# A change to a kernel

A Trainium2 kernel in raw Bass for eight cores. Each change is traced through the code before it is run; then its result is given, and at the end why.

## The inputs

From the reference program:

~~~python
kernel_name = 'mk_vit_tower_cls_d4_tok_img1024_r4_60f518'
~~~

The reference program's inputs, by name, type and shape, before any split over the cores:

~~~text
x: float32 [4, 5, 128, 128]
cls_tok: float32 [1, 1, 256]
L0_tok_W: float32 [320, 256]
L0_tok_gamma: float32 [256]
L0_attn_WQ: float32 [1024, 256]
L0_attn_bQ: float32 [1024]
L0_attn_WK: float32 [1024, 256]
L0_attn_bK: float32 [1024]
L0_attn_WV: float32 [1024, 256]
L0_attn_bV: float32 [1024]
L0_attn_WO: float32 [256, 1024]
L0_attn_bO: float32 [256]
L0_attn_Wg: float32 [1024, 256]
L0_attn_bg: float32 [1024]
L0_attn_alpha_logit: float32 [16, 64]
L0_attn_ln_gamma: float32 [256]
L0_attn_ln_beta: float32 [256]
L0_ffn_w1_shared: float32 [256, 1024]
L0_ffn_w2_shared: float32 [1024, 256]
L0_ffn_w1_routed: float32 [8, 256, 1024]
L0_ffn_w2_routed: float32 [8, 1024, 256]
L0_ffn_w_router: float32 [256, 8]
L1_attn_W_qkv: float32 [3072, 256]
L1_attn_b_qkv: float32 [3072]
L1_attn_W_o: float32 [256, 1024]
L1_attn_b_o: float32 [256]
L1_ffn_Wg: float32 [16, 256]
L1_ffn_W1: float32 [16, 256, 256]
L1_ffn_b1: float32 [16, 256]
L1_ffn_W2: float32 [16, 256, 256]
L1_ffn_b2: float32 [16, 256]
L1_ffn_W3: float32 [16, 256, 256]
L1_ffn_b3: float32 [16, 256]
L2_attn_Wq: float32 [256, 256]
L2_attn_Wk: float32 [256, 256]
L2_attn_Wv: float32 [256, 256]
L2_ffn_classifier_weight: float32 [40, 256]
L2_ffn_e_score_correction_bias: float32 [40]
L2_ffn_gate_up_proj: float32 [40, 256, 256]
L2_ffn_down_proj: float32 [32, 256, 128]
L3_attn_W_in: float32 [256, 1024]
L3_attn_W_delta: float32 [512, 512]
L3_attn_b_delta: float32 [512]
L3_attn_W_B: float32 [512, 16]
L3_attn_W_C: float32 [512, 16]
L3_attn_A_log: float32 [512, 16]
L3_attn_D_param: float32 [512]
L3_attn_W_out: float32 [512, 256]
L3_ffn_gate_w: float32 [8, 256]
L3_ffn_gate_b: float32 [8]
L3_ffn_w1: float32 [8, 1024, 256]
L3_ffn_b1: float32 [8, 1024]
L3_ffn_w2: float32 [8, 256, 1024]
L3_ffn_b2: float32 [8, 256]
~~~

## The kernel

This version passes the check below. Parts that the changes do not touch are left out, as marked.

~~~python
from contextlib import ExitStack
import numpy as np
import concourse.bass as bass
from concourse import mybir
P = 128
D = 256
C = D // P
CORES = 8
B = 4
N = 257
T = N + 1
OWN = 130
PRE = N - OWN
# ... lines 14 to 18 left out
SCW = SC0 + SC1
EMIN, EMAX = -8, 128
NEXP = EMAX - EMIN + 1
BIG = 1e30
H4 = 4
QUADS = 4
HP = 8
A0_W = 4 * C * P + D + 4 + P
# ... lines 27 to 33 stand in the diff
        self.experts, self.rows, self.top, self.width = experts, rows, top, width
        self.ahead, self.lag = ahead, lag
        self.up_load, self.dn_load = up_load, dn_load
        mats = 2 if gated else 1
        self.groups = mt * mats // 2
        self.up_w, self.dn_w = mats * C * mt * P, mt * D
        self.dn_parts = 1 if gated else self.groups
        self.halves = 2 if width > OWN and not gated else 1
        self.piece = width // self.halves + width // self.halves % 2
        self.spread = 0 if gated else T
        self.bank_slots = 4 if width <= OWN else 2
# ... lines 45 to 48 left out
        dn = [(u + self.lag, f"{self.name}_dn", u // self.dn_load, self.dn_load * self.dn_w) for u in range(0, self.units, self.dn_load)]
        return [x[1:] for x in sorted(up + dn, key=lambda x: x[0])]
FFNS = [Ffn("f0", 9, 8, False, 8, 9, 2, T, 1, 0, 1, 1), Ffn("f1", 16, 2, True, 16, 16, 4, T, 3, 4, 2, 4),
        Ffn("f2", 32, 1, True, 40, 33, 6, T, 5, 8, 4, 8), Ffn("f3", 8, 8, False, 8, 8, 1, OWN, 1, 0, 1, 1)]
def columns(*parts):
    at, table = 0, {}
    for n, w in parts:
        table[n] = (at, at + w)
# ... lines 57 to 63 stand in the diff
LOADS = [("a0", n, A0_W) for n in range(HP)] + FFNS[0].loads()
LOADS += [("a1", n, A1_W) for n in range(HP)] + FFNS[1].loads()
LOADS += [("a2", n, A2_W) for n in range(QUADS)] + FFNS[2].loads()
LOADS += [("a3_in", 0, 2048), ("a3_delta", 0, 2048), ("a3_bcout", 0, 128 + 1024)] + FFNS[3].loads()
PLACE = {(what, which): k for k, (what, which, _) in enumerate(LOADS)}
WR_AT, WR_W = {}, 0
for _f in FFNS:
# ... lines 71 to 74 left out
def build(nc, dram, out):
# ... lines 76 to 82 left out
    with ctx:
# ... lines 84 to 86 left out
        def sem(name):
            if name not in sems:
                assert len(sems) < 157, sorted(sems)
                sems[name] = ctx.enter_context(nc.semaphore(name))
            return sems[name]
        HT = sb("HT", [P, C, T])
        HO = sb("HO", [P, C, OWN])
# ... lines 94 to 113 left out
            def take(self, name, *shape, dtype=f32, rows=P):
                t = nc.alloc_sbuf_tensor_at(name, [P] + list(shape), dtype, offset=region + 4 * self.at)
                self.at += (int(np.prod(shape)) + 7) // 8 * 8
                assert region + 4 * self.at <= nc.sbuf_usable_end, (name, self.at)
                return t[tuple([slice(0, rows)] + [slice(None)] * len(shape))]
        ps = ctx.enter_context(nc.psum_tensor("ps", [P, 8, BANK], f32))
        def const(name):
            a, b = CONSTS[name]
            return consts[:, a:b]
        def vec(name):
            a, b = VECS[name]
            return vecs[:, a:b]
        ident, mean_mat = const("ident"), const("mean")
        def spread(col, w):
            return col.unsqueeze(2).broadcast_to([col.shape[0], col.shape[1], w])
        def over(row, n):
            return row.unsqueeze(1).broadcast_to([row.shape[0], n, row.shape[1]])
# ... lines 131 to 133 left out
        def loaded(eng, what, which=0):
            k = PLACE[what, which]
            eng.wait_ge(sem(f"ring{k % RING}"), 16 * (k // RING + 1))
        def parts(w):
            return [slice(0, w // 2), slice(w // 2, w)] if w > OWN else [slice(0, w)]
        def keep_clock(pe, n, x=ident, bank=7):
            for _ in range(n):
                pe.matmul(ps[:, bank, 0:P], x, x, start=True, stop=True)
        class Norm:
# ... lines 143 to 165 left out
            def act(self, act):
# ... lines 167 to 175 left out
                for i, c in self.parts:
                    act.wait_ge(sem("ln_var"), self.n + i)
                    act.activation(SQ[:, 0, c], ps[:, 2 + i, 0:c.stop - c.start], ACT.Ln, bias=eps).then_inc(sem("ln_log"), 1)
                for i, c in self.parts:
                    act.wait_ge(sem("ln_log"), self.n + i)
                    act.activation(SQ[:, 1, c], SQ[:, 0, c], ACT.Exp, scale=-0.5).then_inc(sem("ln_rstd"), 1)
            def dve(self, dve):
                if self.centred:
                    for i, c in self.parts:
                        dve.wait_ge(sem("ln_mean"), self.nc + i)
                        dve.tensor_tensor(XC[:, :, c], self.src[:, :, c], over(ps[:, i, 0:c.stop - c.start], C), ALU.subtract).then_inc(sem("ln_cent"), 1)
                x = XC if self.centred else self.src
                for i, c in self.parts:
                    dve.wait_ge(sem("ln_rstd"), self.n + i)
                    rstd = SQ[:, 1, c]
                    if self.gamma is None:
                        last = dve.tensor_tensor(self.dst[:, :, c], x[:, :, c], over(rstd, C), ALU.mult)
                    else:
                        for k in range(C):
                            last = dve.scalar_tensor_tensor(self.dst[:, k, c], x[:, k, c], self.gamma[:, k:k + 1], rstd, ALU.mult, ALU.mult)
# ... lines 196 to 211 left out
        ar = Arena(floor)
# ... lines 213 to 241 left out
        tok_norm = Norm(HT, HT, (sem("tok_h"), 3), gamma=vec("tok_gamma"))
# ... lines 243 to 247 left out
        ar = Arena(floor)
# ... lines 249 to 265 left out
        def a0_pe(pe):
# ... lines 267 to 294 left out
            def scores(n, heads=range(2)):
                pe.wait_ge(sem("a0_prep"), n + 1)
                pe.wait_ge(sem("a0_prepg"), n + 1)
                for h in heads:
                    rows = slice(64 * h, 64 * h + 64)
# ... lines 300 to 312 left out
                    block(0, P, SC0 + P, k128[rows, 1, :], q0[n % 2][rows, 2 * P:N]).then_inc(sem("pair_s"), 1)
            def mix(n):
# ... lines 315 to 318 left out
                pe.matmul(ps[:, 3, 0:1], const("headones"), lastp[:, n % 2:n % 2 + 1], start=True, stop=True).then_inc(sem("a0_last"), 1)
# ... lines 320 to 325 left out
            def output(n):
                if n == HP - 1:
                    keep_clock(pe, 4)
                pe.wait_ge(sem("pair_og"), n + 1)
                for d in range(C):
                    mm = pe.matmul(ps[:, 3 + 3 * d, 0:N], raw("a0", n)[:, 1024 + d * P:1024 + (d + 1) * P], og0, start=True, stop=True)
                mm.then_inc(sem("pair_y"), 1)
# ... lines 333 to 345 left out
        def decay_act(act):
            act.wait_ge(sem("a0_lg"), 2)
            act.activation(lga[:, 1, :], lga[:, 0, :], ACT.Exp).then_inc(sem("a0_lga"), 1)
            act.wait_ge(sem("a0_lga"), 1)
            act.activation(lga[:, 2, :], lga[:, 1, :], ACT.Ln, bias=1.0).then_inc(sem("a0_lga"), 1)
# ... lines 351 to 353 left out
        def powers(act, pairs):
            for m in pairs:
                act.activation(powt[:, m, :], const("expo"), ACT.Exp, scale=lga[:, 3, m:m + 1])
                act.activation(powr[:, m, :], const("expo_r"), ACT.Exp, scale=lga[:, 3, m:m + 1]).then_inc(sem("a0_pow"), 1)
        def decay_dve(dve):
            dve.tensor_scalar(lga[:, 0, :], vec("alpha"), -1.0, None, ALU.mult).then_inc(sem("a0_lg"), 1)
# ... lines 360 to 371 left out
            dve.tensor_copy(hider[:, :], const("hide"))
# ... lines 373 to 400 left out
        def a0_dve(dve):
# ... lines 402 to 448 left out
            def add(n):
                dve.wait_ge(sem("pair_y"), n + 1)
                for d in range(C):
                    ins = dve.tensor_tensor(HT[:, d, 0:N], HT[:, d, 0:N], ps[:, 3 + 3 * d, 0:N], ALU.add)
# ... lines 453 to 484 left out
        class Layer:
# ... lines 486 to 502 left out
            def sem(self, n):
                return sem(f"ff_{n}")
            def total(self, n):
                f, p = self.f, self.p
                every, plain, split = f.units * f.groups, not f.gated, f.split
                return {"xs": len(parts(f.width)) * split, "xsh": len(parts(f.width)) * split, "wuhi": every * split, "wu": every * split, "wdhi": f.units * f.dn_parts * split, "wd": f.units * f.dn_parts * split,
                        "hps": every, "spread": f.rows * f.gated, "sig": every, "raw": every * f.gated, "raws": f.units * f.gated, "cwb": f.rows,
                        "hi": (f.units if f.gated else every) * split, "hid": (f.units if f.gated else every) * split, "out": f.units, "taken": f.units * plain,
                        "added": f.units if plain else 1, "logits": 1, "cw": 1, "cwps": 1, "cwt": 2,
                        "shifted": p in ("f0", "f2"), "prob": p != "f3", "zero": 2 * (p == "f2")}[n]
# ... lines 513 to 546 left out
            def hidden(self, pe, u, g):
# ... lines 548 to 553 left out
                for i in range(2):
                    a, m = (i, g) if f.gated else (0, 2 * g + i)
                    for k in range(C):
                        col = ((a * C + k) * f.mt + m) * P
# ... lines 558 to 628 left out
            def top(self, dve, k, e, v, r):
                st, s = self.step, 8 - k
                dve.wait_ge(sem("route_preset"), self.presets_done)
                for j in range(self.nt):
                    ins = dve.max(self.top8[:, j, :], v[:, j, 0:e + s])
                yield from st(dve, ins)
                yield from st(dve, dve.tensor_copy(self.top8[:, :, k:8], v[:, :, e:e + s]))
                for j in range(self.nt):
                    ins = dve.match_replace(r[:, j, 0:e + s], self.top8[:, j, :], v[:, j, 0:e + s], 3e38)
# ... lines 638 to 651 left out
            def route_dve(self, dve):
# ... lines 653 to 655 left out
                scale = spread(red[:, 2, :], e)
# ... lines 657 to 664 left out
                if self.p == "f0":
# ... lines 666 to 670 left out
                    last = dve.tensor_tensor(x[:, :, 1:e + 1], x[:, :, 1:e + 1], scale, ALU.mult)
                if self.p == "f1":
# ... lines 673 to 681 left out
                    last = dve.scalar_tensor_tensor(x[:, :, 0:e], x[:, :, 0:e], 2.5, scale, ALU.mult, ALU.mult)
# ... lines 683 to 696 left out
            def turned(self, dve):
                f, half = self.f, self.f.width // self.f.halves
                self.wait(dve, "cwps", 1)
                rows = ps[0:f.rows, f.route_bank + 1, 0:f.width]
                if self.p == "f1":
                    dve.tensor_copy(self.cwt, rows)
                rows = rows.rearrange("p (i t) -> p i t", i=f.halves)
# ... lines 704 to 707 left out
        class Gated(Layer):
# ... lines 709 to 745 left out
                            self.spread_out(pe, v, 6 + v % 2).then_inc(self.sem("spread"), 1)
# ... lines 747 to 749 left out
            def output(self, pe, o):
                f, w = self.f, self.f.width
                self.wait(pe, "wd", o + 1)
                self.wait(pe, "hid", o + 1)
                if self.p == "f1" and o == 0:
                    for d in range(C):
                        pe.matmul(ps[:, 4 + d, 0:w], vec("f1_b2")[0:16, d * P:(d + 1) * P], self.cwt, start=True, stop=False)
                fresh, final = o == 0 and self.p != "f1", o == f.units - 1
                for d in range(C):
                    for m in range(f.mt):
                        mm = split3(pe, ps[:, 4 + d, 0:w], [x[:, m * D + d * P:m * D + (d + 1) * P] for x in self.wd[o % 4]],
                                    [x[:, m, :] for x in self.hid[o % 3]], fresh and m == 0, final and m == f.mt - 1)
                mm.then_inc(self.sem("out"), 1)
# ... lines 763 to 790 left out
            def dve(self, dve):
# ... lines 792 to 794 left out
                for s in self.steps_range():
# ... lines 796 to 800 left out
                    for g in range(f.groups):
                        if s < f.units:
                            G = s * f.groups + g
# ... lines 804 to 806 left out
                            if self.p == "f1":
                                ins = dve.scalar_tensor_tensor(q, x, vec("f1_b3")[:, s * f.mt + g:s * f.mt + g + 1], self.sig[G % 2], ALU.add, ALU.mult)
                            else:
                                ins = dve.tensor_tensor(q, x, self.sig[G % 2], ALU.mult)
# ... lines 811 to 841 left out
        class Plain(Layer):
# ... lines 843 to 853 left out
            def bank(self, G, i):
# ... lines 855 to 865 left out
            def pe(self, pe):
# ... lines 867 to 869 left out
                def unit_hidden(u):
                    for g in range(f.groups):
                        G = u * f.groups + g
# ... lines 873 to 876 left out
                def outputs(u):
                    bank = self.out_bank(u)
# ... lines 879 to 887 left out
                    for d in range(C):
                        for m in range(f.mt):
                            col, first, last = m * D + d * P, m == 0, m == f.mt - 1
                            out = ps[:, bank + d, 0:w]
                            if d == 0 and m % 2 == 0:
                                G = u * f.groups + m // 2 + 1
# ... lines 894 to 912 left out
            def act(self, act):
# ... lines 914 to 919 left out
                for u in range(f.units):
                    for g in range(f.groups):
                        G = u * f.groups + g
# ... lines 923 to 932 left out
                        else:
                            self.wait(act, "out", u - 1)
                            for i in range(2):
                                m = 2 * g + i
                                ins = act.activation(self.hid[u % 2][0][:, m, :], self.bank(G, i), ACT.Relu,
                                                     bias=vec("f3_b1")[:, u * f.mt + m:u * f.mt + m + 1])
# ... lines 939 to 945 left out
            def dve(self, dve):
# ... lines 947 to 949 left out
                def scale(u):
# ... lines 951 to 955 left out
                    if self.p == "f3":
                        for d in range(C):
                            ins = dve.scalar_tensor_tensor(o[:, d, :], x[:, d, :], vec("f3_b2")[:, u * C + d:u * C + d + 1], k, ALU.add, ALU.mult)
                    else:
                        ins = dve.tensor_tensor(o, x, over(k, C), ALU.mult)
                    ins.then_inc(self.sem("taken"), 1)
                for u in range(f.units):
# ... lines 963 to 966 left out
                    for g in range(f.groups):
                        G = u * f.groups + g
# ... lines 969 to 1003 left out
        ar = Arena(attn)
# ... lines 1005 to 1013 left out
        def a1_pe(pe):
# ... lines 1015 to 1036 left out
            def scores(n):
                pe.wait_ge(sem("pair_qk"), HP + n + 1)
                for h in range(2):
                    rows = slice(64 * h, 64 * h + 64)
# ... lines 1041 to 1055 left out
            def output(n):
                if n == HP - 1:
                    keep_clock(pe, 4)
                pe.wait_ge(sem("pair_og"), HP + n + 1)
                for d in range(C):
                    mm = pe.matmul(ps[:, 3 + 3 * d, 0:N], raw("a1", n)[:, 768 + d * P:768 + (d + 1) * P], og1, start=True, stop=True)
                mm.then_inc(sem("pair_y"), 1)
# ... lines 1063 to 1083 left out
            def take(n):
                w = raw("a1", n)
                act.wait_ge(sem("a1_proj"), n + 1)
                act.activation(q1[n % 2], ps[:, 0, 0:N], ACT.Identity, bias=w[:, 1024:1025])
                act.activation(k1[n % 2], ps[:, 1, 0:N], ACT.Identity, bias=w[:, 1025:1026]).then_inc(sem("pair_qk"), 1)
# ... lines 1089 to 1108 left out
        def a1_dve(dve):
# ... lines 1110 to 1131 left out
            def hide(n):
# ... lines 1133 to 1137 left out
            def values(n):
# ... lines 1139 to 1142 left out
                for h in range(2):
                    c = slice(64 * h, 64 * h + 64)
                    ins = dve.tensor_tensor(vs1[:, :, c], vt1[n % 2][:, :, c], spread(rs1[:, h, :], 64), ALU.mult)
                ins.then_inc(sem("a1_vs"), 1)
            def take(n):
                dve.wait_ge(sem("pair_o"), HP + n + 1)
                dve.tensor_copy(og1[:, 0:N - 1], ps[:, 6, 0:N - 1])
                dve.tensor_tensor(og1[:, N - 1:N], ps[:, 6, N - 1:N], vl1[:, n % 2:n % 2 + 1], ALU.add).then_inc(sem("pair_og"), 1)
            def add(n):
                dve.wait_ge(sem("pair_y"), HP + n + 1)
                for d in range(C):
                    ins = dve.tensor_tensor(HT[:, d, 0:N], HT[:, d, 0:N], ps[:, 3 + 3 * d, 0:N], ALU.add)
                ins.then_inc(sem("pair_added"), 1)
# ... lines 1156 to 1175 left out
        ar = Arena(floor)
# ... lines 1177 to 1194 left out
        def a2_pe(pe):
# ... lines 1196 to 1208 left out
            def values(j):
# ... lines 1210 to 1216 left out
                pe.transpose(ps[0:HEADS, b, 2 * P:3 * P], vl2[j], ident).then_inc(sem("a2_vt"), 1)
# ... lines 1218 to 1227 left out
            def turn(n):
# ... lines 1229 to 1239 left out
                pe.transpose(ps[0:HEADS, 2, i * P:(i + 1) * P], z2[:, j, i, :], ident).then_inc(sem("a2_t"), 1)
# ... lines 1241 to 1250 left out
            def output(j):
                c = j % 2
                pe.wait_ge(sem("a2_os"), j + 1)
                pe.matmul(ps[64 * c:64 * c + 64, 3, 0:N], const("unpad")[:, 0:64], os2, start=True, stop=True).then_inc(sem("a2_y"), 1)
# ... lines 1255 to 1268 left out
            pe.wait_ge(sem("a2_vsb"), QUADS)
# ... lines 1270 to 1294 left out
        def a2_act(act):
            n2.act(act)
            def projected(j):
# ... lines 1298 to 1302 left out
                act.copy(v2[j], ps[:, b + 2, 0:N]).then_inc(sem("a2_v"), 1)
# ... lines 1304 to 1326 left out
            act.activation(pl2, ps[0:HEADS, 3, 0:N], ACT.Exp, bias=ml2[:, 0:1], accum_out=ml2[:, 2:3]).then_inc(sem("a2_el"), 1)
# ... lines 1328 to 1333 left out
        def a2_dve(dve):
# ... lines 1335 to 1350 left out
            def normalise(n):
# ... lines 1352 to 1355 left out
                for p, h in pairs:
                    dve.wait_ge(sem("a2_r"), 2 * n + p + 1)
                    dve.tensor_tensor(pr2[i][:, h, :], pr2[i][:, h, :], spread(rs2[:, i, h], N), ALU.mult).then_inc(sem("a2_p"), 1)
# ... lines 1359 to 1366 left out
            def take(n):
                j, i = n // 2, n % 2
                dve.wait_ge(sem("a2_t"), n + 1)
                if j >= 2:
                    dve.wait_ge(sem("a2_o"), j - 1)
                if i == 0 and n:
                    last_column(j)
                dve.tensor_copy(pk2[j % 2][:, i * P:(i + 1) * P], ps[0:HEADS, 2, i * P:(i + 1) * P]).then_inc(sem("a2_g"), 1)
# ... lines 1375 to 1377 left out
            def add(j):
# ... lines 1379 to 1381 left out
                dve.tensor_tensor(h, h, ps[r, 3, 0:N], ALU.add).then_inc(sem("a2_taken"), 1)
# ... lines 1383 to 1413 left out
            for n in range(2, HALVES):
                if n % 2 and n >= 3:
                    heads_out((n - 3) // 2)
                if n % 2 == 0 and n >= 4:
                    add((n - 4) // 2)
# ... lines 1419 to 1426 left out
                    f2.low_up(dve, A2_SPARE[n - 1], 0)
            add(QUADS - 2)
            take(HALVES - 1)
            heads_out(QUADS - 1)
            add(QUADS - 1)
        h_a2 = (sem("a2_taken"), QUADS)
        f2 = Gated(FFNS[2], HT, h_a2)
# ... lines 1434 to 1457 stand in the diff
            loaded(pe, "a3_in")
            for m in range(KT):
# ... lines 1460 to 1552 stand in the diff
            dve.tensor_copy(XN[:, :, 0:OWN], XP[:, :, 0:OWN]).then_inc(sem("a3_xp"), 1)
            first = const("first").bitcast(u32).rearrange("p (c t) -> p c t", t=OWN)
            dve.wait_ge(sem("a3_xp"), 1)
            dve.copy_predicated(XP[:, :, own], first, XN[:, :, 0:OWN]).then_inc(sem("a3_xp"), 1)
            dve.tensor_copy(HO[:, :, :], HT[:, :, own]).then_inc(sem("a3_ho"), 1)
            dve.wait_ge(sem("a3_ho"), 1)
# ... lines 1559 to 1630 stand in the diff
            what, u, _ = LOADS[k]
            return {"a0": (sem("pair_y"), u + 1), "a1": (sem("pair_y"), HP + u + 1), "a2": (sem("a2_proj"), 2 * u + 2),
# ... lines 1633 to 1639 stand in the diff
            return dram["w_" + what][u]
        block = ctx.enter_context(nc.Block())
        @block.sync
        def _(sp):
            tok_load(sp)
            for k, (_, _, words) in enumerate(LOADS):
                if k >= RING:
# ... lines 1647 to 1649 left out
            sp.dma_start(out.rearrange("(c p) t -> p c t", p=P), HO[:, :, :]).then_inc(sem("stored"), 16)
# ... lines 1651 to 1696 left out
def constants(core):
    out = np.zeros((P, CONST_W), np.float32)
    r = np.arange(P)
    def put(name, v):
        a, b = CONSTS[name]
        out[:, a:b] = v
    put("ident", np.eye(P))
    put("mean", 1.0 / D)
    put("headones", r[:, None] // 64 == r[None, :] // 64)
    put("expo", np.arange(EMIN, EMAX + 1)[None])
    put("expo_r", np.arange(EMAX, EMIN - 1, -1)[None])
    seen = np.concatenate([np.arange(N)[None] >= r[:, None], np.arange(P, N)[None] >= r[:, None] + P], 1)
    put("causal", seen)
    put("hide", np.where(seen[:, 0:P], 0.0, -BIG))
    un = np.zeros((P, 2, 64))
    for p in range(P):
        if p % 32 < 16:
            un[p, :, 16 * (p // 32) + p % 32] = 1
    put("unpad", un.reshape(P, -1))
# ... lines 1716 to 1721 stand in the diff
    return np.ascontiguousarray(a.reshape((-1, P) + a.shape[1:]).swapaxes(0, 1))
def pack(*parts):
    return np.concatenate([np.asarray(p, np.float32).reshape(P, -1) for p in parts], 1)
def in_loads(n, units):
    return np.stack([pack(*units[k:k + n]) for k in range(0, len(units), n)])
def layouts(i):
    i = {k: np.asarray(v) for k, v in i.items()}
    a = {}
    x = i["x"].reshape(B, 5, 16, 8, 16, 8).transpose(0, 2, 4, 1, 3, 5).reshape(B, D, PF)
    patches = [by_part(np.concatenate([x[b].T, np.zeros((3 * P - PF, D), np.float32)])) for b in range(B)]
    a["wtok"] = by_part(np.concatenate([i["L0_tok_W"], np.zeros((3 * P - PF, D), np.float32)]))
    def col(v):
        return by_part(v.reshape(-1))
    b2 = np.zeros((P, D), np.float32)
    b2[0:16] = i["L1_ffn_b2"]
    a["vecs"] = pack(col(i["cls_tok"]), col(i["L0_tok_gamma"]), col(i["L0_attn_ln_gamma"]), col(i["L0_attn_ln_beta"]),
                     col(i["L0_attn_bO"]), col(i["L1_attn_b_o"]), col(i["L0_attn_alpha_logit"]), col(i["L3_attn_b_delta"]),
# ... lines 1739 to 1742 left out
    for m in range(HP):
        rows = slice(m * P, (m + 1) * P)
# ... lines 1745 to 1750 left out
    for m in range(HP):
        rows = slice(m * P, (m + 1) * P)
# ... lines 1753 to 1783 left out
    for core in range(CORES):
# ... lines 1785 to 1792 left out
~~~

## The check

Each version is built for the chip and then run in the instruction-level simulator with its race detector on. The run must end, and the outputs must be finite and agree with the reference within bounds. A version can fail by a data race, a semaphore race, a deadlock, NaN or inf, wrong values, a read of memory that it has not written, or a refusal by the build. The simulator fills memory that was never written with NaN and refuses most reads of bytes that still belong to an earlier tile. The race detector takes semaphore waits and drains, with what follows from them, as order. Queue order serves between TensorE's matmuls and transposes, except in the row-tile case below; on another engine it does not order a compute instruction's write after an earlier compute instruction's read, whatever the distance. It also counts as data races, when nothing orders them, two engines on one PSUM bank and 32-partition quadrant, reads included; two matmuls from different row tiles of one tiling mode into one bank and quadrant; and two Pool instructions in which different Q7 cores both read or both write the same 16 partitions, the cores being counted from each operand's start partition. A wait on an engine's compute instruction covers its earlier compute instructions. Most reads of SBUF or PSUM bytes last written under another tensor's name are refused, padding included.

## Change 1, to the kernel above

~~~diff
--- before.py
+++ after.py
@@ -27,7 +27,6 @@
 A1_W = 3 * C * P + D + 3 + P
 A2_W = 3 * C * P
 DI, NS, KT = 512, 16, 4
-NH = NS // 2
 class Ffn:
     def __init__(self, name, units, mt, gated, experts, rows, top, width, ahead, lag, up_load, dn_load):
         self.name, self.units, self.mt, self.gated = name, units, mt, gated
@@ -57,7 +56,7 @@
         at += w
     return table, at
 CONSTS, CONST_W = columns(("ident", P), ("mean", P), ("headones", P), ("expo", NEXP), ("expo_r", NEXP), ("causal", SCW),
-                          ("hide", P), ("unpad", 2 * 64), ("block16", QUADS * 16), ("first", C * OWN), ("carry", 1))
+                          ("hide", P), ("unpad", 2 * 64), ("block16", QUADS * 16), ("first", C * OWN), ("carry", 1), ("late", 1))
 VECS, VEC_W = columns(("cls", C), ("tok_gamma", C), ("ln_gamma", C), ("ln_beta", C), ("bO0", C), ("bO1", C), ("alpha", 8),
                       ("b_delta", 4), ("A_log", 64), ("D_param", 4), ("gate_b", 8), ("score_b", 40),
                       ("f1_b1", 32), ("f1_b3", 32), ("f1_b2", D), ("f3_b1", 64), ("f3_b2", 16))
@@ -1434,24 +1433,42 @@
         XP = XN2
         n3 = Norm(HT, XP, f2.done())
         ar = Arena(a3_floor)
+        SCAN = N - 1
+        PAIRS = NS // 2
+        STEPS = KT * PAIRS
         u3, r3, d3 = ar.take("u3", KT, N), ar.take("r3", KT, OWN), ar.take("d3", KT, N)
-        ab3 = ar.take("ab3", KT, N)
-        bct3 = ar.take("bct3", N, rows=2 * NS)
-        du3 = ar.take("du3", KT, N)
-        y3 = [ar.take(f"y3{i}", OWN) for i in range(2)]
+        ab3, du3 = ar.take("ab3", KT, N), ar.take("du3", KT, N)
+        y3 = [ar.take(f"y3{i}", OWN) for i in range(KT)]
         a3c, a3e = ar.take("a3c", KT * NS), ar.take("a3e", KT * NS)
-        b3 = [ar.take(f"b3{i}", NH, N) for i in range(2)]
-        c3 = [ar.take(f"c3{i}", NH, OWN) for i in range(2)]
-        hb3 = [ar.take(f"hb3{i}", NH, N) for i in range(3)]
-        dA3 = [ar.take(f"dA3{i}", NH, N) for i in range(2)]
-        HB = len(hb3)
+        b03, h03, bt3 = ar.take("b03", NS), ar.take("h03", KT, NS), ar.take("bt3", 2, NS)
+        dg3 = ar.take("dg3", 2, NS, P)
+        dt3 = [ar.take(f"dt3{i}", 2, P) for i in range(2)]
+        ct3 = ar.take("ct3", OWN)
+        c3 = ar.take("c3", NS, OWN)
+        dA3 = [ar.take(f"dA3{i}", 2, SCAN) for i in range(4)]
+        hb3 = [ar.take(f"hb3{i}", 2, SCAN) for i in range(4)]
+        DA, HB = len(dA3), len(hb3)
+        BC_AHEAD = 4
+        state_bank = [4, 5, 6, 7]
         wbc3 = raw("a3_bcout")[:, 0:KT * 2 * NS].rearrange("p (k n) -> p k n", n=2 * NS)
         wo3 = raw("a3_bcout")[:, KT * 2 * NS:KT * 2 * NS + KT * D].rearrange("p (k d) -> p k d", d=D)
         win3 = raw("a3_in").rearrange("p (k m) -> p k m", m=2 * DI)
         wde3 = raw("a3_delta").rearrange("p (k m) -> p k m", m=DI)
-        bcd = nc.dram_tensor("state_rows", (2 * NS, N), f32, kind="Internal").ap()
         own = slice(PRE, N)
-        r_bank = [5, 6, 7, 4]
+        kept = slice(PRE - 1, SCAN)
+        def res_out(m):
+            return ps[:, 4 + m, 0:OWN]
+        def c_out(j):
+            return ps[:, 3 - j % 2, 0:2 * OWN]
+        def y_out(ct):
+            return ps[:, 1 + ct % 2, 0:OWN]
+        def z_out(d):
+            return ps[:, 3 - 2 * d, 0:OWN]
+        def state_in(q):
+            return ps[:, state_bank[q % BC_AHEAD], :].rearrange("p (n t) -> p n t", t=SCAN)
+        bt_out = [ps[:, 1, t * NS:(t + 1) * NS] for t in range(2)]
+        b0_out, ct_out = ps[:, 1, 2 * NS:3 * NS], ps[0:NS, 2, 0:OWN]
+        delta_out, dt_out = ps[:, 0, 0:N], ps[:, 0, 0:2 * P]
         def a3_pe(pe):
             n3.pe(pe)
             pe.wait_ge(sem("a3_xp"), 2)
@@ -1460,93 +1477,150 @@
                 for k in range(C):
                     mm = pe.matmul(ps[:, m, 0:N], win3[:, k, m * P:(m + 1) * P], XP[:, k, 0:N], start=(k == 0), stop=(k == C - 1))
                 mm.then_inc(sem("a3_ups"), 1)
-            loaded(pe, "a3_bcout")
-            for k in range(KT):
-                pe.wait_ge(sem("a3_u"), k + 1)
-                mm = pe.matmul(ps[0:2 * NS, 4, 0:N], wbc3[:, k, :], u3[:, k, :], start=(k == 0), stop=(k == KT - 1))
-            mm.then_inc(sem("a3_bcps"), 1)
-            loaded(pe, "a3_delta")
-            for m in range(KT):
-                for k in range(KT):
-                    mm = pe.matmul(ps[:, m, 0:N], wde3[:, k, m * P:(m + 1) * P], u3[:, k, :], start=(k == 0), stop=(k == KT - 1))
-                mm.then_inc(sem("a3_deps"), 1)
-            pe.wait_ge(sem("a3_bct"), 1)
             for m in range(KT):
                 for k in range(C):
-                    mm = pe.matmul(ps[:, r_bank[m], 0:OWN], win3[:, k, DI + m * P:DI + (m + 1) * P], XP[:, k, own], start=(k == 0), stop=(k == C - 1))
+                    mm = pe.matmul(res_out(m), win3[:, k, DI + m * P:DI + (m + 1) * P], XP[:, k, own], start=(k == 0), stop=(k == C - 1))
                 mm.then_inc(sem("a3_rps"), 1)
-            pe.wait_ge(sem("a3_pre"), KT)
-            def total(ct, hf):
-                n = 2 * ct + hf
-                if hf == 0 and ct >= 2:
+            def delta(m):
+                if m:
+                    pe.wait_ge(sem("a3_dt"), m)
+                for k in range(KT):
+                    if m == 0:
+                        pe.wait_ge(sem("a3_u"), k + 1)
+                    mm = pe.matmul(delta_out, wde3[:, k, m * P:(m + 1) * P], u3[:, k, :], start=(k == 0), stop=(k == KT - 1))
+                mm.then_inc(sem("a3_deps"), 1)
+            def columns_of_b():
+                for t in range(2):
+                    for k in range(KT):
+                        pe.matmul(bt_out[t], u3[:, k, 1 + t * P:1 + (t + 1) * P], wbc3[:, k, 0:NS], start=(k == 0), stop=(k == KT - 1))
+                for k in range(KT):
+                    mm = pe.matmul(b0_out, u3[:, k, 0:1].broadcast_to([P, P]), wbc3[:, k, 0:NS], start=(k == 0), stop=(k == KT - 1))
+                mm.then_inc(sem("a3_btps"), 1)
+            def rows_of_c():
+                for k in range(KT):
+                    mm = pe.matmul(ct_out, wbc3[:, k, NS:2 * NS], u3[:, k, own], start=(k == 0), stop=(k == KT - 1))
+                mm.then_inc(sem("a3_ctps"), 1)
+            def spread_c(j):
+                pe.wait_ge(sem("a3_ct"), 1)
+                if j >= 4:
+                    pe.wait_ge(sem("a3_cact"), j - 3)
+                elif j >= 2:
+                    pe.wait_ge(sem("a3_cdve"), j - 1)
+                for i in range(2):
+                    n = 2 * j + i
+                    mm = pe.matmul(c_out(j)[:, i * OWN:(i + 1) * OWN], ident[:, n:n + 1].broadcast_to([P, P]), ct3, start=True, stop=True)
+                mm.then_inc(sem("a3_cps"), 1)
+            def turn_du(ct):
+                pe.wait_ge(sem("a3_du"), ct + 1)
+                for t in range(2):
+                    mm = pe.transpose(dt_out[:, t * P:(t + 1) * P], du3[:, ct, 1 + t * P:1 + (t + 1) * P], ident)
+                mm.then_inc(sem("a3_dtps"), 1)
+            def inputs(q):
+                ct, j = q // PAIRS, q % PAIRS
+                if j == 0:
+                    turn_du(ct)
+                    pe.wait_ge(sem("a3_dt"), ct + 1)
+                if ct == 0:
+                    if j < 4:
+                        pe.wait_ge(sem("a3_dg_low"), 2 * (j + 1))
+                    else:
+                        pe.wait_ge(sem("a3_dg_high"), 2 * (j - 3))
+                if q == 0:
+                    pe.wait_ge(sem("a3_r"), KT)
+                if q >= BC_AHEAD:
+                    pe.wait_ge(sem("a3_scan"), q - BC_AHEAD + 1)
+                for t in range(2):
+                    mm = pe.matmul(state_in(q)[:, :, t * P:(t + 1) * P], dt3[ct % 2][:, t, :], dg3[:, t, 2 * j:2 * j + 2, :], start=True, stop=True)
+                mm.then_inc(sem("a3_dbu"), 1)
+            def total(q):
+                ct, j = q // PAIRS, q % PAIRS
+                if j == 0 and ct >= 2:
                     pe.wait_ge(sem("a3_yd"), ct - 1)
-                for i in range(NH):
-                    if i % (NH // 2) == 0:
-                        pe.wait_ge(sem("a3_hc"), 2 * n + 1 + i // (NH // 2))
-                    mm = pe.matmul(ps[:, ct % 2, 0:OWN], ident, hb3[n % HB][:, i, own], start=(hf == 0 and i == 0), stop=(hf == 1 and i == NH - 1))
-                mm.then_inc(sem("a3_sum"), 1)
-            def output(ct):
-                if ct == 0:
-                    pe.wait_ge(sem("a3_r"), KT)
+                pe.wait_ge(sem("a3_hc"), q + 1)
+                rows = 1 if j % 2 else 2
+                for i in range(rows):
+                    mm = pe.matmul(y_out(ct), ident, hb3[q % HB][:, i, kept], start=(j == 0 and i == 0), stop=(j == PAIRS - 1 and i == rows - 1))
+                mm.then_inc(sem("a3_tot"), 1)
+            def output(ct, d):
                 pe.wait_ge(sem("a3_y"), ct + 1)
-                for d in range(C):
-                    mm = pe.matmul(ps[:, 4 + d, 0:OWN], wo3[:, ct, d * P:(d + 1) * P], y3[ct % 2], start=(ct == 0), stop=(ct == KT - 1))
-                mm.then_inc(sem("a3_o"), 1)
-            for ct in range(KT):
+                mm = pe.matmul(z_out(d), wo3[:, ct, d * P:(d + 1) * P], y3[ct], start=(ct == 0), stop=(ct == KT - 1))
                 if ct == KT - 1:
-                    keep_clock(pe, 8)
-                total(ct, 0)
-                if ct:
-                    output(ct - 1)
-                if ct == KT - 1:
-                    keep_clock(pe, 9)
-                total(ct, 1)
-            keep_clock(pe, 4)
-            output(KT - 1)
+                    mm.then_inc(sem("a3_o"), 1)
+            loaded(pe, "a3_delta")
+            delta(0)
+            loaded(pe, "a3_bcout")
+            columns_of_b()
+            rows_of_c()
+            spread_c(0)
+            spread_c(1)
+            for q in range(BC_AHEAD):
+                inputs(q)
+                spread_c(q + 2)
+                if q == 1:
+                    delta(1)
+            for q in range(STEPS):
+                if q < 2:
+                    spread_c(q + 6)
+                if q in (PAIRS - 3, 2 * PAIRS - 3):
+                    delta(q // PAIRS + 2)
+                if q + BC_AHEAD < STEPS:
+                    inputs(q + BC_AHEAD)
+                if q:
+                    total(q - 1)
+                if q % PAIRS == 3 and q > PAIRS:
+                    output(q // PAIRS - 1, 0)
+            for ct in range(KT - 1):
+                output(ct, 1)
+            total(STEPS - 1)
+            keep_clock(pe, 4, bank=7)
+            for d in range(C):
+                output(KT - 1, d)
         def a3_act(act):
             n3.act(act)
             act.activation(a3e, vec("A_log"), ACT.Exp).then_inc(sem("a3_ae"), 1)
             for m in range(KT):
                 act.wait_ge(sem("a3_ups"), m + 1)
                 act.activation(u3[:, m, :], ps[:, m, 0:N], ACT.Silu).then_inc(sem("a3_u"), 1)
-            act.wait_ge(sem("a3_bcps"), 1)
-            act.copy(bct3, ps[0:2 * NS, 4, 0:N]).then_inc(sem("a3_bct"), 1)
-            act.wait_ge(sem("a3_bct"), 1)
-            act.dma_start(bcd, bct3).then_inc(sem("a3_bcd"), 16)
-            def softplus(n, m):
-                e = ab3[:, m, :]
-                act.wait_ge(sem("a3_pre"), m.stop)
-                act.activation(e, d3[:, m, :], ACT.Abs).then_inc(sem("a3_abs"), 1)
-                act.wait_ge(sem("a3_abs"), n + 1)
-                act.activation(e, e, ACT.Exp, scale=-1.0).then_inc(sem("a3_sp"), 1)
-                act.wait_ge(sem("a3_sp"), 2 * n + 1)
-                act.activation(e, e, ACT.Ln, bias=1.0).then_inc(sem("a3_sp"), 1)
-            def decays(n):
-                ct, hf, a = n // 2, n % 2, dA3[n % 2]
-                act.wait_ge(sem("a3_delta"), 1 if ct == 0 else 2)
-                if n >= 2:
-                    act.wait_ge(sem("a3_dafree"), n - 1)
-                for i in range(NH):
-                    col = ct * NS + hf * NH + i
-                    e = act.activation(a[:, i, 1:N], d3[:, ct, 1:N], ACT.Exp, scale=a3c[:, col:col + 1])
-                e.then_inc(sem("a3_exp"), 1)
-                act.wait_ge(sem("a3_exp"), n + 1)
-                act.activation(a[:, :, PRE:PRE + 1], a[:, :, PRE:PRE + 1], ACT.Copy, scale=const("carry")).then_inc(sem("a3_da"), 1)
-            act.wait_ge(sem("a3_bcd"), 16)
-            for i in range(2):
-                act.dma_start(b3[i], bcd[NH * i:NH * (i + 1), :].unsqueeze(0).broadcast_to([P, NH, N])).then_inc(sem(f"a3_b{i}"), 16)
-            softplus(0, slice(0, 1))
-            for i in range(2):
-                act.dma_start(c3[i], bcd[NS + NH * i:NS + NH * (i + 1), own].unsqueeze(0).broadcast_to([P, NH, OWN])).then_inc(sem(f"a3_c{i}"), 16)
-            act.wait_ge(sem("a3_a"), 3)
-            decays(0)
-            softplus(1, slice(1, KT))
-            decays(1)
             for m in range(KT):
                 act.wait_ge(sem("a3_rps"), m + 1)
-                act.activation(r3[:, m, :], ps[:, r_bank[m], 0:OWN], ACT.Silu).then_inc(sem("a3_r"), 1)
-            for n in range(2, 2 * KT):
-                decays(n)
+                act.activation(r3[:, m, :], res_out(m), ACT.Silu).then_inc(sem("a3_r"), 1)
+            def softplus(m):
+                e = ab3[:, m, :]
+                act.wait_ge(sem("a3_deps"), m + 1)
+                act.activation(e, delta_out, ACT.Abs, bias=vec("b_delta")[:, m:m + 1]).then_inc(sem("a3_sp"), 1)
+                act.wait_ge(sem("a3_sp"), 3 * m + 1)
+                act.activation(e, e, ACT.Exp, scale=-1.0).then_inc(sem("a3_sp"), 1)
+                act.wait_ge(sem("a3_sp"), 3 * m + 2)
+                act.activation(e, e, ACT.Ln, bias=1.0).then_inc(sem("a3_sp"), 1)
+            def decays(q):
+                ct, j = q // PAIRS, q % PAIRS
+                act.wait_ge(sem("a3_delta"), ct + 1)
+                if q >= DA:
+                    act.wait_ge(sem("a3_scan"), q - DA + 1)
+                for i in range(2):
+                    col = ct * NS + 2 * j + i
+                    e = act.activation(dA3[q % DA][:, i, :], d3[:, ct, 1:N], ACT.Exp, scale=a3c[:, col:col + 1])
+                e.then_inc(sem("a3_da"), 1)
+            def take_turned(ct):
+                act.wait_ge(sem("a3_dtps"), ct + 1)
+                if ct >= 2:
+                    act.wait_ge(sem("a3_dbu"), PAIRS * (ct - 1))
+                act.copy(dt3[ct % 2], dt_out.rearrange("p (t d) -> p t d", d=P)).then_inc(sem("a3_dt"), 1)
+            def take_c(j):
+                act.wait_ge(sem("a3_cps"), j + 1)
+                act.copy(c3[:, 2 * j:2 * j + 2, :], c_out(j).rearrange("p (n t) -> p n t", t=OWN)).then_inc(sem("a3_cact"), 1)
+            softplus(0)
+            act.wait_ge(sem("a3_a"), 1)
+            for q in range(STEPS):
+                decays(q)
+                if q == 0:
+                    take_turned(0)
+                if 2 <= q < PAIRS:
+                    take_c(q)
+                if q % PAIRS == PAIRS - 5 and q < (KT - 1) * PAIRS:
+                    softplus(q // PAIRS + 1)
+                if q % PAIRS == PAIRS - 2 and q < (KT - 1) * PAIRS:
+                    take_turned(q // PAIRS + 1)
         def a3_dve(dve):
             n3.dve(dve)
             dve.wait_ge(*n3.done())
@@ -1559,72 +1633,99 @@
             dve.copy_predicated(HO[:, :, :], first, HT[:, :, 0:OWN]).then_inc(sem("a3_ho"), 1)
             dve.wait_ge(sem("a3_ae"), 1)
             dve.tensor_scalar(a3c, a3e, -1.0, None, ALU.mult).then_inc(sem("a3_a"), 1)
-            for i in range(2):
-                dve.memset(dA3[i][:, :, 0:1], 0.0).then_inc(sem("a3_a"), 1)
-            def softplus(n, m):
-                dve.wait_ge(sem("a3_sp"), 2 * n + 2)
-                dve.scalar_tensor_tensor(d3[:, m, :], d3[:, m, :], 0.0, ab3[:, m, :], ALU.max, ALU.add).then_inc(sem("a3_delta"), 1)
-            for m in range(KT):
-                dve.wait_ge(sem("a3_deps"), m + 1)
-                dve.tensor_scalar(d3[:, m, :], ps[:, m, 0:N], vec("b_delta")[:, m:m + 1], None, ALU.add).then_inc(sem("a3_pre"), 1)
-                if m == 1:
-                    softplus(0, slice(0, 1))
-            dve.wait_ge(sem("a3_du"), 1)
-            dve.wait_ge(sem("a3_b0"), 16)
-            dve.tensor_tensor(hb3[0], b3[0], over(du3[:, 0, :], NH), ALU.mult).then_inc(sem("a3_dbu_own"), 1)
-            def scan(n):
-                hf = n % 2
-                h, a = hb3[n % HB], dA3[n % 2]
-                dve.wait_ge(sem("a3_da"), n + 1)
-                if n:
-                    dve.wait_ge(sem("a3_dbu"), n)
-                dve.wait_ge(sem("a3_dbu_own"), n + 1)
-                flat = h.rearrange("p n t -> p (n t)")
-                dve.tensor_tensor_scan(flat, a.rearrange("p n t -> p (n t)"), flat, 0.0, ALU.mult, ALU.add).then_inc(sem("a3_dafree"), 1)
-                if n + 1 < 2 * KT:
-                    m, to = n + 1, hb3[(n + 1) % HB][:, NH - 1, :]
-                    dve.wait_ge(*((sem("a3_du"), 1) if m < 2 else (sem("a3_du_rest"), 1)))
-                    if m < 2:
-                        dve.wait_ge(sem(f"a3_b{m % 2}"), 16)
-                    if m >= HB:
-                        dve.wait_ge(sem("a3_sum"), m - HB + 1)
-                    dve.tensor_tensor(to, b3[m % 2][:, NH - 1, :], du3[:, m // 2, :], ALU.mult).then_inc(sem("a3_dbu_own"), 1)
-                dve.wait_ge(sem("a3_dafree"), n + 1)
-                dve.wait_ge(sem(f"a3_c{hf}"), 16)
-                for i in (slice(0, NH // 2), slice(NH // 2, NH)):
-                    dve.tensor_tensor(h[:, i, own], h[:, i, own], c3[hf][:, i, :], ALU.mult).then_inc(sem("a3_hc"), 1)
+            dve.memset(ct3, 0.0).then_inc(sem("a3_ctz"), 1)
+            def positive(m):
+                dve.wait_ge(sem("a3_sp"), 3 * m + 1)
+                dve.tensor_scalar(d3[:, m, :], delta_out, vec("b_delta")[:, m:m + 1], 0.0, ALU.add, ALU.max).then_inc(sem("a3_pre"), 1)
+            def softplus(m):
+                dve.wait_ge(sem("a3_pre"), m + 1)
+                dve.wait_ge(sem("a3_sp"), 3 * m + 3)
+                dve.tensor_tensor(d3[:, m, :], d3[:, m, :], ab3[:, m, :], ALU.add).then_inc(sem("a3_delta"), 1)
+                dve.wait_ge(sem("a3_delta"), m + 1)
+                dve.tensor_tensor(du3[:, m, :], d3[:, m, :], u3[:, m, :], ALU.mult).then_inc(sem("a3_du"), 1)
+            def start(m):
+                dve.wait_ge(sem("a3_b0"), 1)
+                dve.wait_ge(sem("a3_du"), m + 1)
+                dve.tensor_scalar(h03[:, m, :], b03, du3[:, m, 0:1], None, ALU.mult).then_inc(sem("a3_h0"), 1)
+            def diagonals(j):
+                n = slice(2 * j, 2 * j + 2)
+                dve.scalar_tensor_tensor(dg3[:, 0, n, :], over(ident, 2), const("late"), spread(bt_out[0][:, n], P), ALU.mult, ALU.mult).then_inc(sem("a3_dg_low"), 1)
+                dve.tensor_tensor(dg3[:, 1, n, :], over(ident, 2), spread(bt_out[1][:, n], P), ALU.mult).then_inc(sem("a3_dg_low"), 1)
+            def take_c(j):
+                dve.wait_ge(sem("a3_cps"), j + 1)
+                dve.tensor_copy(c3[:, 2 * j:2 * j + 2, :], c_out(j).rearrange("p (n t) -> p n t", t=OWN)).then_inc(sem("a3_cdve"), 1)
+            def scan(q):
+                ct, j = q // PAIRS, q % PAIRS
+                dve.wait_ge(sem("a3_da"), q + 1)
+                dve.wait_ge(sem("a3_dbu"), q + 1)
+                if j == 0:
+                    dve.wait_ge(sem("a3_h0"), ct + 1)
+                if q >= HB:
+                    dve.wait_ge(sem("a3_tot"), q - HB + 1)
+                for i in range(2):
+                    n = 2 * j + i
+                    ins = dve.tensor_tensor_scan(hb3[q % HB][:, i, :], dA3[q % DA][:, i, :], state_in(q)[:, i, :], h03[:, ct, n:n + 1], ALU.mult, ALU.add)
+                ins.then_inc(sem("a3_scan"), 1)
             def finish(ct):
-                y = y3[ct % 2]
-                dve.wait_ge(sem("a3_sum"), 2 * ct + 2)
-                if ct >= 2:
-                    dve.wait_ge(sem("a3_o"), ct - 1)
-                dve.scalar_tensor_tensor(y, u3[:, ct, own], vec("D_param")[:, ct:ct + 1], ps[:, ct % 2, 0:OWN], ALU.mult, ALU.add).then_inc(sem("a3_yd"), 1)
+                y = y3[ct]
+                dve.wait_ge(sem("a3_tot"), PAIRS * (ct + 1))
+                dve.wait_ge(sem("a3_r"), KT)
+                dve.scalar_tensor_tensor(y, u3[:, ct, own], vec("D_param")[:, ct:ct + 1], y_out(ct), ALU.mult, ALU.add).then_inc(sem("a3_yd"), 1)
                 dve.wait_ge(sem("a3_yd"), ct + 1)
                 dve.tensor_tensor(y, y, r3[:, ct, :], ALU.mult).then_inc(sem("a3_y"), 1)
-            for ct in range(KT):
-                scan(2 * ct)
-                if ct == 0:
-                    softplus(1, slice(1, KT))
-                    dve.wait_ge(sem("a3_delta"), 2)
-                    dve.tensor_tensor(du3[:, 1:KT, :], d3[:, 1:KT, :], u3[:, 1:KT, :], ALU.mult).then_inc(sem("a3_du_rest"), 1)
-                else:
+            positive(0)
+            dve.wait_ge(sem("a3_btps"), 1)
+            dve.tensor_scalar(bt3[:, 0, :], bt_out[0], const("late"), None, ALU.mult).then_inc(sem("a3_bt"), 1)
+            dve.tensor_copy(bt3[:, 1, :], bt_out[1]).then_inc(sem("a3_bt"), 1)
+            dve.tensor_scalar(b03, b0_out, const("carry"), None, ALU.mult).then_inc(sem("a3_b0"), 1)
+            diagonals(0)
+            dve.wait_ge(sem("a3_ctps"), 1)
+            dve.wait_ge(sem("a3_ctz"), 1)
+            dve.tensor_copy(ct3[0:NS, :], ct_out).then_inc(sem("a3_ct"), 1)
+            softplus(0)
+            start(0)
+            diagonals(1)
+            take_c(0)
+            diagonals(2)
+            take_c(1)
+            diagonals(3)
+            for q in range(STEPS):
+                ct, j = q // PAIRS, q % PAIRS
+                scan(q)
+                if ct + 1 < KT:
+                    if j == PAIRS - 6:
+                        positive(ct + 1)
+                    if j == PAIRS - 4:
+                        softplus(ct + 1)
+                        start(ct + 1)
+                if j == 2 and ct:
                     finish(ct - 1)
-                scan(2 * ct + 1)
             finish(KT - 1)
             dve.wait_ge(sem("a3_ho"), 2)
-            dve.wait_ge(sem("a3_o"), KT)
-            dve.tensor_tensor(HO[:, :, :], HO[:, :, :], ps[:, 4:6, 0:OWN], ALU.add).then_inc(sem("a3_added"), 1)
+            for d in range(C):
+                dve.wait_ge(sem("a3_o"), d + 1)
+                ins = dve.tensor_tensor(HO[:, d, :], HO[:, d, :], z_out(d), ALU.add)
+            ins.then_inc(sem("a3_added"), 1)
         def a3_pool(pool):
-            pool.wait_ge(sem("a3_delta"), 1)
-            pool.tensor_tensor(du3[:, 0, :], d3[:, 0, :], u3[:, 0, :], ALU.mult).then_inc(sem("a3_du"), 1)
-            for n in range(1, 2 * KT):
-                ct, hf = n // 2, n % 2
-                pool.wait_ge(*((sem("a3_du"), 1) if ct == 0 else (sem("a3_du_rest"), 1)))
-                if n < 3:
-                    pool.wait_ge(sem(f"a3_b{hf}"), 16)
-                if n >= HB:
-                    pool.wait_ge(sem("a3_sum"), n - HB + 1)
-                pool.tensor_tensor(hb3[n % HB][:, 0:NH - 1, :], b3[hf][:, 0:NH - 1, :], over(du3[:, ct, :], NH - 1), ALU.mult).then_inc(sem("a3_dbu"), 1)
+            pool.wait_ge(sem("a3_bt"), 2)
+            for j in range(4, PAIRS):
+                n = slice(2 * j, 2 * j + 2)
+                for t in range(2):
+                    pool.tensor_tensor(dg3[:, t, n, :], over(ident, 2), spread(bt3[:, t, n], P), ALU.mult).then_inc(sem("a3_dg_high"), 1)
+            for q in range(STEPS):
+                ct, j = q // PAIRS, q % PAIRS
+                pool.wait_ge(sem("a3_scan"), q + 1)
+                if q < 2:
+                    pool.wait_ge(sem("a3_cdve"), q + 1)
+                elif q < PAIRS:
+                    pool.wait_ge(sem("a3_cact"), q - 1)
+                h = hb3[q % HB]
+                if j % 2:
+                    pool.tensor_tensor(h[:, :, kept], h[:, :, kept], c3[:, 2 * j:2 * j + 2, :], ALU.mult).then_inc(sem("a3_hm"), 1)
+                    pool.wait_ge(sem("a3_hm"), q // 2 + 1)
+                    pool.tensor_tensor(h[:, 0, kept], h[:, 0, kept], h[:, 1, kept], ALU.add).then_inc(sem("a3_hc"), 1)
+                else:
+                    pool.tensor_tensor(h[:, :, kept], h[:, :, kept], c3[:, 2 * j:2 * j + 2, :], ALU.mult).then_inc(sem("a3_hc"), 1)
         h_a3 = (sem("a3_added"), 1)
         f3 = Plain(FFNS[3], HO, h_a3)
         def freed(k):
@@ -1633,7 +1734,7 @@
                     "f0_up": f0.at("wu", 4 * (u + 1)), "f0_dn": f0.at("wd", 4 * (u + 1)),
                     "f1_up": f1.at("wu", 2 * 2 * (u + 1)), "f1_dn": f1.at("wd", 4 * (u + 1)),
                     "f2_up": f2.at("wu", 4 * (u + 1)), "f2_dn": f2.at("wd", 8 * (u + 1)),
-                    "a3_in": (sem("a3_rps"), KT), "a3_delta": (sem("a3_deps"), KT), "a3_bcout": (sem("a3_o"), KT),
+                    "a3_in": (sem("a3_rps"), KT), "a3_delta": (sem("a3_deps"), KT), "a3_bcout": (sem("a3_o"), C),
                     "f3_up": f3.at("hps", 4 * (u + 1)), "f3_dn": f3.at("out", u + 1)}[what]
         def source(k):
             what, u, _ = LOADS[k]
@@ -1716,6 +1817,7 @@
     put("block16", np.concatenate([H4 * j + r[:, None] // 32 == np.arange(16)[None] for j in range(QUADS)], 1))
     put("first", 1.0 - core % 2)
     put("carry", core % 2)
+    put("late", np.where(r[:, None] + 1 < PRE, core % 2, 1))
     return out
 def by_part(a):
     a = np.asarray(a)
~~~

### Trace

1. Hunks in order.
- `NH` goes.
- `CONSTS` gains a one-column `late`.
- The a3 arena is rebuilt: B, C and decay buffers become `b03`, `h03`, `bt3`, `dg3`, `dt3`, `ct3`, `c3`, four `dA3` and four `hb3`. The DRAM tensor `state_rows` goes, and PSUM helpers name banks 0 to 7.
- `a3_pe`, `a3_act`, `a3_dve` and `a3_pool` are rewritten around 32 steps q = 8·ct + j, with new semaphores.
- `a3_bcout` is freed at `a3_o` ≥ C.
- `constants` fills `late`.

2. Does the arena fit? Old words: 4912 (u3, r3, d3, ab3, bct3, du3) + 272 + 128 + 4112 + 2080 + 6168 + 4112 = 21784. New words: 4648 + 544 + 128 + 112 + 4096 + 512 + 136 + 2080 + 2048 + 2048 = 16352. It shrinks. `CONST_W` grows by one word.

3. Semaphore names. Sixteen are new (btps, ctps, cps, cact, cdve, ct, ctz, dtps, dt, dg_low, dg_high, scan, tot, bt, h0, hm). Twelve go (bcps, bct, bcd, abs, exp, dafree, b1, c0, c1, dbu_own, du_rest, sum), while `a3_b0` is kept with a new producer. The net is +4 against `assert len(sems) < 157`. The full count is in lines left out, so a small doubt stays.

4. Arithmetic. The scan covers times 1..256 at index time−1. The start is `h03` = B(0)·carry·du(0). The input matmul gives sum over s of dt[s, ch]·diag(B[s, n]), which is du·B. On even cores time 126 must hold zero: `late` is 0 where r+1 < 127, so times 1..126 get nothing, and carry 0 clears the start. Times 129..256 need no mask. `kept` = 126..255 is 130 columns, times 127..256, matching `own`. Softplus is max(x+b,0) + ln(1+exp(−|x+b|)), with b given both in the Abs bias and in `positive`. Values agree.

5. C rows. `ct_out` is 16 partitions. `ct3` is zeroed whole, `a3_ctz` is waited, then rows 0:16 are copied. The matmul with a broadcast ident column contracts over 128 partitions, so rows 16..127 must be finite, and the memset closes that. The output is row n on all partitions.

6. Bank 0. `delta(0)` starts after `a3_u` ≥ 1, when ScalarE has read bank 0. Abs reads it, and `positive` waits `a3_sp` ≥ 3m+1, so the two readers are apart. `turn_du(0)` waits `a3_du` ≥ 1, which follows `a3_pre` and the Abs. `delta(1)` waits `a3_dt` ≥ 1. `delta(2)` at q=5 comes after `inputs(8)` at q=4, and `delta(3)` at q=13 after `inputs(16)` at q=12. Ordered.

7. Bank 1. B columns are written after all four `a3_u`. Their three groups run one after another, so a later `first_mm` clears bits only of finished groups, as the Trainium skill's PSUM page says. VectorE reads end with `diagonals(3)`, `dg_low` = 8, awaited by `inputs(3)`. `total(0)` then writes bank 1. For ct=2, `total(16)` waits `a3_yd` ≥ 1. Could `output(0,1)` hit `y_out(2)` still being read? `output(2,0)` at q=27 waited `a3_y` ≥ 3, so `finish(2)` is over.

8. Banks 2 and 3. `c_out(0)` is bank 3, `c_out(1)` bank 2, written after `a3_ct` ≥ 1, when `ct_out` has been read. j=2,3 wait `a3_cdve` 1,2, and j=4..7 wait `a3_cact` 1..4, the copies of j−2. Does `take_c(7)` precede `total(8)` in bank 2? `total(8)` waits `a3_hc` ≥ 9, and the Pool step q=7 waited `a3_cact` ≥ 6, the last copy. The same edge covers `take_c(6)` before `output(0,0)` in bank 3. `z_out(0)` keeps a group open in bank 3 over many steps, but no other start lands there after q=1.

9. Banks 4 to 7. Residual matmuls follow `a3_xp` ≥ 2, thus f2's end. `inputs(0)` waits `a3_r` ≥ 4. `inputs(q)` waits `a3_scan` ≥ q−3, the scan that read this bank. Each output is [128, 2, 128] in 512 words; two starts touch disjoint columns and nothing accumulates. `keep_clock` in bank 7 follows `total(31)`, which needs `a3_hc` 32 and so scan 31.

10. SBUF reuse. `decays(q)` waits `a3_scan` ≥ q−3. `scan(q)` waits `a3_tot` ≥ q−3, and that total waited for Pool. Odd j: product, `a3_hm` ≥ q//2+1 (q=1→1, q=31→16), then the sum into row 0, and `total` takes one row. `dt3` at ct=2 waits `a3_dbu` ≥ 8, at ct=3 ≥ 16. `c3`: Pool waits cdve for q<2, cact ≥ q−1 for 2..7, and later trips hold these already. `y3` has four buffers. Pool reads `consts` after `a3_bt` ≥ 2, behind VectorE. All Pool operands start at partition 0.

11. Deadlock, first trips. `inputs(0)` needs du 1, dt 1 (ScalarE after `decays(0)`) and dg_low 2: all reachable. `spread_c(4)` needs `take_c(2)`, which needs cps 3, issued after `inputs(0)`. `spread_c(6)` needs `take_c(4)` after `decays(4)`, that is scan 1, whose inputs are done.

12. Middle trip. `inputs(8)` at q=4 blocks for du 2 (VectorE after `scan(4)`) and dt 2 (ScalarE after `decays(6)`, scan ≥ 3). `scan(4)` needs tot 1 and dbu 5, both issued. `softplus(1)` needs sp 6 from ScalarE at q=3, fed by `delta(1)`. `positive(2)` after `scan(10)` waits for ScalarE q=11, which needs scan ≥ 8. `inputs(16)` at q=12 needs du 3 after `scan(12)`, and `scan(12)` needs tot 9, from q=9. `finish(0)` after `scan(10)` needs tot 8, from q=8. No cycle.

13. Last trips. After the loop `output(0..2,1)` need y 3, present. `total(31)` needs hc 32. `finish(3)` needs tot 32. `output(3,d)` raises `a3_o` to 1 then 2. VectorE reads bank 3 while TensorE writes bank 1. `freed` asks for 2, reachable.

14. Legality. `tensor_tensor_scan` takes dA3 in SBUF, one PSUM tensor and an SBUF scalar; the diagonals take one PSUM tensor. Pool touches only SBUF, through the `bt3` copy. Zero-step stationary operands are reads; the Trainium skill does not forbid them.

15. Weighing: no fault was found. The riskiest access is `output(ct,1)` in bank 1, shared with `y_out(2)`, closed by `pe.wait_ge(sem("a3_y"), ct + 1)` at q=27. The remaining doubt is the semaphore limit and lines left out. The forecast is a pass.

Verdict before the run: it passes the check (chance of passing: 82 in 100).

### Result

The version passed the check. It also gave the right result on a Trainium2 chip.

## Why change 1 passed

A near version failed with a data race:

~~~text
PsumBankConflict: PSUM bank conflict (core 0): Activation READ(ps) and the earlier PE WRITE(ps) both use PSUM bank 5, partitions 0-31, and nothing orders them: the earlier instruction is PE instruction #3582 and engine Activation is only synchronized with PE instructions through #3578.
Prior Instruction I-4913 :  PE Matmult out=[dt.float32@ps_set+2820:[[4096, 128], [1, 130]]] in=[dt.float32@XN2_set+385:[[516, 128], [1, 130]], dt.float32@ring_set+14080:[[16384, 128], [1, 128]]] start_tensor_calc=False stop_tensor_calc=True tile_size=(128, 128) tile_position=(0, 0)  update:S[a3_rps]++1
[cut]
~~~

From that version to this one (the hunks that bear on the fault; 13 others are left out):

~~~diff
--- before.py
+++ after.py
@@ -1457,14 +1457,17 @@
         own = slice(PRE, N)
         kept = slice(PRE - 1, SCAN)
-        def delta_out(m):
-            return ps[:, 7, 0:N] if m == 0 else ps[:, 1, OWN:OWN + N]
         def res_out(m):
-            return ps[:, 5, m * OWN:(m + 1) * OWN] if m < 3 else ps[:, 6, 0:OWN]
+            return ps[:, 4 + m, 0:OWN]
         def c_out(j):
-            return ps[:, 1 - j % 2, OWN:3 * OWN]
+            return ps[:, 3 - j % 2, 0:2 * OWN]
+        def y_out(ct):
+            return ps[:, 1 + ct % 2, 0:OWN]
+        def z_out(d):
+            return ps[:, 3 - 2 * d, 0:OWN]
         def state_in(q):
             return ps[:, state_bank[q % BC_AHEAD], :].rearrange("p (n t) -> p n t", t=SCAN)
-        bt_out = [ps[:, 4, t * NS:(t + 1) * NS] for t in range(2)]
-        b0_out, ct_out, dt_out = ps[:, 4, 2 * NS:3 * NS], ps[0:NS, 4, 64:64 + OWN], ps[:, 4, 2 * P:4 * P]
+        bt_out = [ps[:, 1, t * NS:(t + 1) * NS] for t in range(2)]
+        b0_out, ct_out = ps[:, 1, 2 * NS:3 * NS], ps[0:NS, 2, 0:OWN]
+        delta_out, dt_out = ps[:, 0, 0:N], ps[:, 0, 0:2 * P]
         def a3_pe(pe):
             n3.pe(pe)
~~~

The easiest place to break is the overlap of the residual projections with ScalarE's reads. TensorE issues four of them back to back, each raising `a3_rps`, and ScalarE starts on the first at `act.wait_ge(sem("a3_rps"), m + 1)`. That wait covers only projections up to m, so later ones may still be writing.

The check counts two engines on one PSUM bank and quadrant as a race, even at disjoint columns. This rule is in the check's text and the Trainium skill's PSUM page.

The near version packed m = 0, 1, 2 into bank 5 with `ps[:, 5, m * OWN:(m + 1) * OWN]`. Its message names the PE write at `ps_set+2820`. Since 5·512 + 260 = 2820, this is m = 2. Each projection has two matmuls. #3582 closes m = 2 and #3578 closes m = 0, so the reader is likely the Silu of m = 0.

Here `return ps[:, 4 + m, 0:OWN]` gives each projection its own bank, 4 to 7, so the m + 1 wait suffices. The next writers of those banks are the state inputs. They stay behind `pe.wait_ge(sem("a3_r"), KT)`, and later reuse waits on `a3_scan`.

The trace in hindsight. Step 9 came closest to the deciding place: it put the residual writes after `a3_xp` and the reuse of banks 4 to 7 after `a3_r` ≥ 4. It never asked whether ScalarE reads projection m while TensorE writes a later one, the kind of pair that broke the near version (the reported write is m = 2); `4 + m` closes it.

The recounts hold: 21784 and 16352 words, 16 new and 12 dropped semaphores, and the waits at q = 4, 12 and 27. The pass settles the semaphore limit left open in step 3, and that the build accepts the zero-step stationary operands of step 14. Step 3's total rested on left-out lines.

To carry over. When results that TensorE produces one after another are drained by another engine under a per-result wait, check that no later result goes into the bank and quadrant being read, even at other columns.
